# A change to a kernel

A Trainium2 kernel in raw Bass. Each change is traced through the code before it is run; then its result is given, and at the end why.

## The inputs

The reference program's inputs, by name, type and shape:

~~~text
x: float32 [64, 64, 256]
ctx_2048: float32 [64, 64, 256]
mask_BxS2_ff1: float32 [64, 64]
g_xattn: float32 [2]
g_ffn: float32 [2]
L0_xattn_Wq: float32 [64, 64]
L0_xattn_bq: float32 [64]
L0_xattn_Wk: float32 [64, 64]
L0_xattn_bk: float32 [64]
L0_xattn_Wv: float32 [64, 64]
L0_xattn_bv: float32 [64]
L0_xattn_Wo: float32 [64, 64]
L0_xattn_bo: float32 [64]
L0_ffn_router_w: float32 [256, 8]
L0_ffn_gate_proj: float32 [8, 256, 128]
L0_ffn_up_proj: float32 [8, 256, 128]
L0_ffn_down_proj: float32 [8, 128, 256]
L1_xattn_Wq: float32 [256, 256]
L1_xattn_bq: float32 [256]
L1_xattn_Wk: float32 [256, 256]
L1_xattn_bk: float32 [256]
L1_xattn_Wv: float32 [256, 256]
L1_xattn_bv: float32 [256]
L1_xattn_Wqf: float32 [64, 16]
L1_xattn_Wkf: float32 [64, 16]
L1_xattn_Wo: float32 [256, 256]
L1_xattn_bo: float32 [256]
L1_ffn_ln_w: float32 [256]
L1_ffn_ff_ln_w: float32 [256]
L1_ffn_wq: float32 [256, 2048]
L1_ffn_wk: float32 [256, 512]
L1_ffn_wv: float32 [256, 512]
L1_ffn_wo: float32 [2048, 256]
L1_ffn_wg: float32 [256, 16]
L1_ffn_w1: float32 [16, 256, 256]
L1_ffn_w3: float32 [16, 256, 256]
L1_ffn_w2: float32 [16, 256, 256]
~~~

## The kernel

This version passes the check below. Parts that the changes do not touch are left out, as marked.

~~~python
from contextlib import ExitStack
import numpy as np
import concourse.bass as bass
from concourse import mybir
fp32 = mybir.dt.float32
fp32r = mybir.dt.float32r
ALU = mybir.AluOpType
ACT = mybir.ActivationFunctionType
AX = mybir.AxisListType.X
BATCH, SEQ, DIM = 64, 64, 256
ROWS = BATCH * SEQ
PART = 128
# ... lines 13 to 20 left out
        self.live = not isinstance(k, int) or 0 <= self.n < TILES
# ... lines 22 to 319 left out
def stage_softmax_attention(nc, x_in, x_out, ctx, c):
    HEADS, GROUPS, KC, T, HALF, PAIRS = 16, 4, 8, 256, 2, 8
# ... lines 322 to 327 left out
    with st:
# ... lines 329 to 333 left out
        w_out = sb("w_out", [PART, PART])
        cos_t, sin_t = sb("cos", [PART, 2 * T]), sb("sin", [PART, 2 * T])
# ... lines 336 to 356 left out
        ps = lambda n, w: st.enter_context(nc.psum_tensor("soft_" + n, [PART, w], fp32))
        p_a, p_b = ps("pa", 4 * T), ps("pb", 4 * T)
        p_o, p_x = ([ps(f"{n}{i}", 2 * T) for i in range(2)] for n in ("po", "px"))
# ... lines 360 to 383 left out
        live = lambda n: 0 <= n < TILES
# ... lines 385 to 395 left out
        with nc.Block() as block:
            @block.sync
            def _(sp):
                for dst, src in ((w_in, c["sa_w_in"]), (w_out, c["sa_w_out"]), (cos_t, c["sa_cos"]),
# ... lines 400 to 500 left out
            def _(act):
# ... lines 502 to 513 left out
                def keep(t, g):
                    if live(t):
# ... lines 516 to 518 left out
                        act.activation(o_raw[:, t % 2, g, :], p_o[g % 2][:, 0:T], ACT.Copy).then_inc(o_out, 1)
# ... lines 520 to 583 left out
            def _(dve):
# ... lines 585 to 591 left out
                def rope(n, rotated):
                    if not live(n):
                        return
                    table, out, done = (sin_t, by_sin, sin_done) if rotated else (cos_t, by_cos, cos_done)
# ... lines 596 to 614 left out
                for i in every:
                    new = i + 5
                    maxima(i, 0)
                    if live(new):
                        dve.wait_ge(x_in_s[new // LOAD % 4], 16 * (new // RING + 1))
                        dve.bn_stats(stats[:], xt[:, new % RING, :]).then_inc(stats_ready, 1)
                        dve.wait_ge(stats_ready, 2 * new + 1)
                        dve.bn_aggr(mv[:], stats[:]).then_inc(stats_ready, 1)
                        dve.wait_ge(stats_ready, 2 * new + 2)
                        past(dve, rstd_ready, new)
                        dve.tensor_scalar_add(var_eps[:], mv[:, 1:2], EPS).then_inc(var_ready, 1)
                    if i == 4:
                        route.prepare(dve)
                    if routed(i - 4):
                        dve.wait_ge(xo_ready, i - 3)
                        route.spread(dve, i - 4, lambda t: xo[:, t % KEEP, :])
                    maxima(i, 1)
                    rope(i + 4, False)
                    maxima(i, 2)
                    maxima(i, 3)
                    rope(i + 4, True)
                    maxima(i, 4)
                    if live(new):
                        dve.wait_ge(rstd_ready, new + 1)
                        dve.scalar_tensor_tensor(out=low[:], in0=mv[:, 0:1], scalar=-1.0, in1=rstd[:],
                                                 op0=ALU.mult, op1=ALU.mult).then_inc(low_ready, 1)
                    maxima(i, 5)
                    maxima(i, 6)
                    if routed(i - 4):
                        route.centre(dve, i - 4)
                    maxima(i, 7)
                    if routed(i - 6) and (i - 5) % STRETCH == 0:
                        route.choose(dve, i - 5 - STRETCH, STRETCH, i - 5)
                    if i == RANK - 1:
                        route.tally(dve)
                    if i == RANK + 1:
                        route.place(dve)
                    if i == RANK + 3:
                        route.weigh(dve)
                    t = i - 1
                    if live(t):
                        dve.wait_ge(pack_in[t % 2], PACK * (t // 2 + 1))
                        past(dve, on_ready, t)
                        dve.reciprocal(rsum[:], sums[:, t % 2, :]).then_inc(rsum_ready, 1)
            @block.tensor
            def _(pe):
                pe.wait_ge(const_in, 16 * NCONST)
                pe.matmul(p_x[0][:, 0:8], w_out[:], cols[:], start=True, stop=True).then_inc(bias_mm, 1)
                pe.wait_ge(ident_ready, 1)
                pe.wait_ge(shift_ready, 1)
                def both(i, k):
                    n, m = (i + 1, k + 4) if k < 4 else (i + 2, k - 4)
                    if live(i) and k == 0:
                        pe.wait_ge(peak_in[i % 2], 64 * (i // 2 + 1))
                    if live(n) and m == 0:
                        pe.wait_ge(rep_in[n % 4], REP * (n // 4 + 1))
                    for h in range(2):
                        if live(i):
                            past(pe, prob_ready, 2 * (PAIRS * i + k) + h - 1)
                        if live(n):
                            past(pe, a_done, 2 * (PAIRS * n + m) + h - 1)
                        for c in range(HALF):
                            out = slice((2 * h + c) * T, (2 * h + c + 1) * T)
                            if live(i):
                                g, rows = pair(k)
                                of, at = slice(32 * rows[h], 32 * rows[h] + SPLIT + 1), T + c * PART
                                mm = pe.matmul(p_b[:, out], rep[of, i % 4, g, at:at + PART], rep[of, i % 4, g, 0:T],
                                               start=True, stop=True)
                                if c == HALF - 1:
                                    mm.then_inc(b_ready, 1)
                            if live(n):
                                g, rows = pair(m ^ 1)
                                of, at = slice(32 * rows[h], 32 * rows[h] + SPLIT), c * PART
                                mm = pe.matmul(p_a[:, out], rep[of, n % 4, g, at:at + PART], rep[of, n % 4, g, T:2 * T],
                                               start=True, stop=True)
                                if c == HALF - 1:
                                    mm.then_inc(a_ready, 1)
                def values(i, g):
                    if not live(i):
                        return
                    pe.wait_ge(prob_ready, 2 * (PAIRS * i + 2 * g + 2))
                    pe.wait_ge(vaug_ready, i + 1)
                    past(pe, o_out, GROUPS * i + g - 1)
                    for sc in range(HALF):
                        for j in range(4):
                            mm = pe.matmul(p_o[g % 2][32 * j:32 * j + 32, 0:T], vaug[:, i % 4, sc, 4 * g + j, :],
                                           prob[:, (2 * g + j // 2) % 4, j % 2, sc * T:(sc + 1) * T],
                                           start=(sc == 0), stop=(sc == HALF - 1), tile_position=(0, 32 * j))
                    mm.then_inc(pv_done, 1)
                def project(n, rotated):
                    if not live(n):
                        return
                    r = int(rotated)
                    if rotated:
                        pe.wait_ge(cos_done, 2 * (n + 1))
                    else:
                        pe.wait_ge(xn_ready, n + 1)
                        pe.wait_ge(c_in_s[n // LOAD % 4], 16 * (n // RING + 1))
                        past(pe, sin_done, 2 * n)
                        past(pe, y_ready, n - 6)
                    pe.matmul(p_x[1][:, 0:T], w_in[:, r, :], xn[:, n % 2, :], start=True, stop=True)
                    pe.matmul(p_x[1][:, T:2 * T], w_in[:, 2 + r, :], ct[:, n % RING, :], start=True, stop=True
                              ).then_inc(qkrot_ready if rotated else qk_ready, 1)
                for i in every:
                    both(i, 0)
                    project(i + 4, False)
                    both(i, 1)
                    values(i - 1, 3)
                    if routed(i - 6):
                        route.grade(pe, i - 6, 1, p_x[0][:, T:T + 8], turned)
                    both(i, 2)
                    project(i + 4, True)
                    both(i, 3)
                    values(i, 0)
                    both(i, 4)
                    n, v = i + 1, i + 3
                    past(pe, vaug_ready, min(v, TILES))
                    past(pe, peak_ready, min(n, TILES))
                    past(pe, route.score_out, min(i - 5, ROUTED))
                    past(pe, route.ht_ready, min(i - 5, ROUTED))
                    if i > RANK:
                        pe.wait_ge(route.rank_out, 1)
                    if i > RANK + 1:
                        pe.wait_ge(route.map_out, 1)
                    mm = None
                    if live(n):
                        pe.wait_ge(a_done, 2 * PAIRS * (n + 1))
                        for tc in range(HALF):
                            mm = pe.matmul(p_x[0][:, T + tc * PART:T + (tc + 1) * PART], top[:, n % 2, tc, :], ident[:],
                                           start=True, stop=True)
                    if live(v):
                        for sc in range(HALF):
                            mm = pe.matmul(p_x[0][:, sc * PART:(sc + 1) * PART],
                                           ct[:, v % RING, sc * PART:(sc + 1) * PART], w_in[:, 4, :], start=True, stop=True)
                    if mm is not None:
                        mm.then_inc(v_ready, 1)
                    both(i, 5)
                    values(i, 1)
                    both(i, 6)
                    t = i - 2
                    if live(t):
                        pe.wait_ge(on_ready, t + 1)
                        past(pe, sin_done, 2 * min(i + 5, TILES))
                        past(pe, y_ready, t)
                        pe.matmul(p_x[1][:, 0:T], w_out[:], on[:, t % 2, :], start=True, stop=True).then_inc(wo_ready, 1)
                    both(i, 7)
                    if routed(i - 5) or i in (RANK, RANK + 1):
                        past(pe, vaug_ready, min(i + 4, TILES))
                        past(pe, peak_ready, min(i + 2, TILES))
                    if routed(i - 5):
                        route.turn(pe, i - 5, 1, p_x[0], ident_f[:])
                    if i == RANK:
                        route.rank(pe, p_x[0])
                    if i == RANK + 1:
                        route.map_blocks(pe, p_x[0], ident_f)
                    values(i, 2)
def _rows():
    r = np.arange(128)
    return (4 * (r % 4) + r // 32) * 8 + r // 4 % 8
def _tables():
    f = np.float32
    inv = f(1.0) / f(10000.0) ** (np.arange(0, 8, 2, dtype=f) / f(8))
    ang = np.arange(256, dtype=f)[None, :] * np.tile(inv, 2)[:, None].astype(f)
    cos8, sin8 = np.cos(ang).astype(f), np.sin(ang).astype(f)
    sin8 = sin8 * np.array([-1] * 4 + [1] * 4, f)[:, None]
    s = f(1 / np.sqrt(8.0))
    of = _rows() % 8
    return {"sa_cos": np.concatenate([cos8[of] * s, cos8[of]], 1).astype(f),
            "sa_sin": np.concatenate([sin8[of] * s, sin8[of]], 1).astype(f)}
def _layout_softmax_attention(a):
    f = np.float32
    perm = np.arange(64).reshape(8, 2, 4)[:, ::-1].reshape(64)
    rows = _rows()
    w_in = np.zeros((128, 5, 128), f)
    Wq, Wk, Wv, Wo = (np.asarray(a[f"L0_xattn_W{n}"]) for n in "qkvo")
    for n, w in enumerate((Wq, Wq[perm], Wk, Wk[perm], Wv)):
        for b in range(2):
            w_in[64 * b:64 * b + 64, n, 64 * b:64 * b + 64] = w.T
    w_in[:, 0:4, :] = w_in[:, 0:4, rows]
    w_out = np.zeros((128, 128), f)
    for r, at in enumerate(rows):
        w_out[r, 64 * (at // 64):64 * (at // 64) + 64] = Wo[:, at % 64]
    cols = np.zeros((128, 8), f)
    bq, bk, bo, bv = (np.asarray(a[f"L0_xattn_b{n}"]) for n in ("q", "k", "o", "v"))
    for n, b in enumerate((bq, bq[perm], bk, bk[perm])):
        cols[:, n] = np.tile(b, 2)[rows]
    cols[:, 4] = np.tile(bo, 2)
    cols[31::32, 5] = -1
    cols[:, 6] = np.asarray(a["g_xattn"])[0]
    cols[:, 7] = np.tile(bv, 2)[rows]
    return {"sa_w_in": w_in, "sa_w_out": w_out, "sa_cols": cols}
CHUNK = 512
CHUNKS = ROWS // CHUNK
def experts(nc, name, x_in, x_out, w_gate, w_up, w_down, c, EXPERTS, HIDDEN, TOP, norm, skip=None, then=None):
    KC = DIM // PART
    MC = HIDDEN // PART
    COUNT = MOE_TILES[name]
    EVERY = 2
    SUMS = 3 * KC // MC
    STORE_LAG, LOAD_LAG = 4, 5
    PARTS = len(COUNT)
    FIRST = [sum(COUNT[:h]) for h in range(PARTS)]
    tiles_of = lambda h: range(FIRST[h], FIRST[h] + COUNT[h])
    NEW = COUNT[1]
    GRP = 4
    GROUPS = NEW // GRP
    BLOCKS = [moe_blocks(n, EXPERTS, TOP) for n in COUNT]
    START = [sum(BLOCKS[:h]) for h in range(PARTS)]
    ALL = sum(BLOCKS)
    part_of = lambda b: max(h for h in range(PARTS) if START[h] <= b)
    SLOTS = [n * PART for n in BLOCKS]
    W2 = 2 * HIDDEN
    RAWS = 8 // MC
    held = c[name + "_held"]
    HELD = 3 if then is None else 12
    AHEAD = MC == 1
    st = ExitStack()
    sem = lambda n: nc.alloc_semaphore(f"{name}_{n}")
    xs_rows = c["moe_rows"]
    ys_rows = [nc.dram_tensor(f"{name}_ys_rows", (SLOTS[0], DIM), fp32, kind="Internal").ap(), c["moe_ys"][0:SLOTS[1], :]]
    with st:
# ... lines 836 to 868 left out
        bank = lambda n: own.enter_context(nc.psum_tensor(f"{name}_{n}", [PART, CHUNK], fp32))
# ... lines 870 to 1278 left out
class LinearEarly:
# ... lines 1280 to 1284 left out
    def __init__(self, nc, st, x_in, x_out, ctx, c):
# ... lines 1286 to 1291 left out
        self.w_out = sb("w_out", [PART, KC, DIM])
# ... lines 1293 to 1310 left out
    def load_consts(self, sp):
        for dst, name in ((self.w_out, "la_w_out"), (self.ident, "ident"), (self.cols, "la_cols"),
# ... lines 1313 to 1351 left out
class LinearAttention:
    def __init__(self, early, st):
# ... lines 1354 to 1357 left out
        held_w, w_hi, w_lo, w_out = early.held_w, early.w_hi, early.w_lo, early.w_out
# ... lines 1359 to 1371 left out
        bank = lambda n: st.enter_context(nc.psum_tensor(f"la_{n}", [PART, CHUNK], fp32))
# ... lines 1373 to 1384 left out
        def live(ch):
            return 0 <= ch.n < CHUNKS
# ... lines 1387 to 1524 left out
        def tensor(pe):
# ... lines 1526 to 1533 left out
            def output(r):
                pe.wait_ge(ot_ready, r.n + 1)
                past(pe, y_ready, r.n)
                for k in range(KC):
                    mm = pe.matmul(p_y[:, DIM:2 * DIM], o_t[:, r.slot, k * PART:(k + 1) * PART],
                                   w_out[:, k, :], start=(k == 0), stop=(k == KC - 1))
# ... lines 1540 to 1652 left out
def stage_causal_attention(nc, x_in, z_out, c):
# ... lines 1654 to 1664 left out
    with st:
# ... lines 1666 to 1689 left out
        bank = lambda n, w=1: st.enter_context(nc.psum_tensor(f"ca_{n}", [PART, w * CHUNK], fp32))
        p_s, p_p, p_t = bank("ps", 2), bank("pp"), bank("p_t")
        p_o, p_y = [bank(f"po{i}") for i in range(2)], [bank(f"py{i}") for i in range(2)]
# ... lines 1693 to 1726 left out
        live = lambda n: 0 <= n < STEPS
# ... lines 1728 to 1749 left out
        with nc.Block() as block:
# ... lines 1751 to 1840 left out
            def _(act):
# ... lines 1842 to 1863 left out
                for n in steps:
                    now = projected(n)
                    if live(n - 2):
                        for rho in range(2):
                            act.wait_ge(pv_ready, n - 1)
                            past(act, y_ready, n - 2)
                            act.activation(ot_hi[:, rho:RQ:2, :].rearrange("p r (t q) -> p r t q", t=2),
                                           p_o[rho][:].rearrange("p (t r q) -> p r t q", t=2, r=2), ACT.Copy
# ... lines 1872 to 1924 left out
            def _(dve):
# ... lines 1926 to 1983 left out
                for n in steps:
# ... lines 1985 to 1996 left out
                    if live(n - 2):
                        for rho in range(2):
                            dve.wait_ge(othi_ready, 2 * (n - 2) + rho + 1)
                            at = ot_hi[:, rho:RQ:2, :].rearrange("p r (t q) -> p r t q", t=2)
                            dve.tensor_tensor(ot_lo[:, rho:RQ:2, :].rearrange("p r (t q) -> p r t q", t=2),
                                              p_o[rho][:].rearrange("p (t r q) -> p r t q", t=2, r=2), at.bitcast(fp32),
# ... lines 2003 to 2062 left out
            def _(pe):
# ... lines 2064 to 2145 left out
                def values(n):
# ... lines 2147 to 2155 left out
                    for t in range(2):
                        for b in range(2):
                            for rho in range(2):
                                for s in range(2):
                                    rows, at = slice(HD * rho, HD * rho + HD), (2 * kp + s) * HD
                                    quarter = lambda a: a.rearrange("p (t r b q) -> p t r b q", t=2, r=2, b=2)
                                    mm = pe.matmul(quarter(p_o[rho][HD * s:HD * s + HD, :])[:, t, :, b, :],
# ... lines 2163 to 2292 left out
~~~

## The check

Each version is built for the chip and then run in the instruction-level simulator with its race detector on. The run must end, and the outputs must be finite and agree with the reference within bounds. A version can fail by a data race, a semaphore race, a deadlock, NaN or inf, wrong values, a read of memory that it has not written, or a refusal by the build. The simulator fills memory that was never written with NaN and refuses most reads of bytes that still belong to an earlier tile. The race detector takes semaphore waits and drains, with what follows from them, as order. Queue order serves between TensorE's matmuls and transposes, except in the row-tile case below; on another engine it does not order a compute instruction's write after an earlier compute instruction's read, whatever the distance. It also counts as data races, when nothing orders them, two engines on one PSUM bank and 32-partition quadrant, reads included; two matmuls from different row tiles of one tiling mode into one bank and quadrant; and two Pool instructions in which different Q7 cores both read or both write the same 16 partitions, the cores being counted from each operand's start partition. A wait on an engine's compute instruction covers its earlier compute instructions. Most reads of SBUF or PSUM bytes last written under another tensor's name are refused, padding included.

## Change 1, to the kernel above

~~~diff
--- before.py
+++ after.py
@@ -695,6 +695,7 @@
                     pe.wait_ge(prob_ready, 2 * (PAIRS * i + 2 * g + 2))
                     pe.wait_ge(vaug_ready, i + 1)
                     past(pe, o_out, GROUPS * i + g - 1)
+                    pe.matmul(p_o[g % 2][:, T:2 * T], w_out[:], cos_t[:, 0:T], start=True, stop=True)
                     for sc in range(HALF):
                         for j in range(4):
                             mm = pe.matmul(p_o[g % 2][32 * j:32 * j + 32, 0:T], vaug[:, i % 4, sc, 4 * g + j, :],
~~~

### Trace

1. There is one hunk, in `values(i, g)` on the PE queue. It adds `pe.matmul(p_o[g % 2][:, T:2 * T], w_out[:], cos_t[:, 0:T], start=True, stop=True)` after three waits and before the `sc`/`j` loop. It writes columns 256 to 511 of `p_o[0]` or `p_o[1]` on all four quadrants, and reads `w_out` [128,128] and `cos_t` columns 0 to 255. No semaphore, tile or shape is altered.

2. Are the operands legal? `w_out[:]` is already stationary in `pe.matmul(p_x[0][:, 0:8], w_out[:], cols[:], ...)`. `cos_t` comes from `sb("cos", [PART, 2 * T])`, the same call form as `sb("w_out", [PART, PART])` with no dtype named, so both take the same default. Contraction is 128 partitions on each side, M is 128 and N is 256. The output is 256 fp32 = 1024 B, at byte 1024 of a 2048 B bank, so it ends at 2048 and stays in one bank. PSUM is the destination, as TensorE needs. The operands fit each other.

3. Who writes `w_out` and `cos_t` before the first read? The sync loop names `(w_out, c["sa_w_out"])` and `(cos_t, c["sa_cos"])` in the same tuple list. The PE stream opens with `pe.wait_ge(const_in, 16 * NCONST)`. The increment line is left out, but `NCONST` times 16 has the form of a full count over that list. The printed reader of `cos_t` is `rope`, which picks it as a table. `_tables` gives `sa_cos` 512 columns, so columns 0 to 255 are finite cosines. A read beside DVE's SBUF read is no conflict.

4. Can the new write collide with ACT in the same bank and quadrants? ACT reads `p_o[g % 2][:, 0:T]` in `keep`, then `.then_inc(o_out, 1)`. Disjoint columns do not help, since the Trainium skill on PSUM counts collisions by bank and quadrant. With G = 4i + g, the wait is `past(pe, o_out, GROUPS * i + g - 1)`, which is G - 1.
 - i=0: g=0 gives -1 and g=1 gives 0; both banks are fresh.
 - i=0, g=2: count 1, so the copy of G=0 from `p_o[0]` is done.
 - i=5, g=3: G=23, count 22, so G=21 on `p_o[1]` is done.
 - The last tile, g=3, follows the same rule: G - 2 is the previous user.
 The definition of `past` is left out; the arithmetic fits a wait for that count. The added line stands after this wait, so the old read is ordered before the new write.

5. Can ACT's next read overlap the new matmul? The last value matmul carries `mm.then_inc(pv_done, 1)`. The new matmul's return value is not assigned, so `mm` still names the `sc=1, j=3` instruction. ACT's wait on `pv_done` is in left-out lines; a wait on that increment covers earlier PE instructions, and matmuls complete in program order. The new write ends before the increment.

6. Does `start=True` on the shared bank break accumulation? It clears the written-bits of the whole 2 KiB bank in all four quadrants, then sets columns 256 to 511. Afterwards each `j` at `sc=0` uses `start=(sc == 0)` in its own quadrant 32j, clears that quadrant again and writes columns 0 to 255; `sc=1` then adds. The new matmul sits before the `sc` loop, never between `sc=0` and `sc=1`. Group G - 2 in this bank was finished and copied. G - 1 lies in the other bank. The sums are untouched.

7. Are two row tiles writing one bank and quadrant? The value matmuls use `tile_position=(0, 32 * j)` with all 128 partitions of `vaug` and `prob`: row position 0, column tiles. The new one also spans all rows from row 0. No differing row tile exists, so PE queue order serves.

8. Are columns T:2T of `p_o` used elsewhere? Within the printed PE body, `p_o` appears only in `values`; `route` calls receive `p_x[0]`, and `project` writes `p_x[1]`. `keep` reads 0:T. Banks are 2+2+2+2 = 8, so `p_o` shares none with another live tensor. The product is written and never consumed by a printed line.

9. Could it stall? No wait or increment is added, and `if not live(i): return` still guards the call. The neighbours, the `o_out` wait and the first value matmul, keep their order. The cost is extra PE time only.

10. No fault was found. The riskiest access is the write into a bank that ACT copies from; `past(pe, o_out, GROUPS * i + g - 1)` closes it, and the later `start=(sc == 0)` closes the written-bits question. The forecast is a pass with unchanged outputs.

Verdict before the run: it passes the check (chance of passing: 95 in 100).

### Result

The version passed the check. It also gave the right result on a Trainium2 chip.

## Why change 1 passed

A near version failed with a data race:

~~~text
PsumBankConflict: PSUM bank conflict (core 0): PE WRITE(soft_po0) and the earlier Activation READ(soft_po0) both use PSUM bank 4, partitions 0-31, and nothing orders them: the earlier instruction is Activation instruction #35 and engine PE is only synchronized with Activation instructions through #34.
Prior Instruction I-1953 : ACT Activation wait:S[soft_pv]>=1 out=[dt.float32@soft_o_raw_set:[[2048, 128], [1, 256]]] in=[dt.float32@soft_po0_set:[[512, 128], [1, 256]], 0, 1, 0] func=ActivationFunctionType.Copy  update:S[soft_o_out]++1
[cut]
~~~

From that version to this one:

~~~diff
--- before.py
+++ after.py
@@ -696,4 +696,5 @@
                     pe.wait_ge(vaug_ready, i + 1)
                     past(pe, o_out, GROUPS * i + g - 1)
+                    pe.matmul(p_o[g % 2][:, T:2 * T], w_out[:], cos_t[:, 0:T], start=True, stop=True)
                     for sc in range(HALF):
                         for j in range(4):
@@ -716,9 +717,5 @@
                     pe.matmul(p_x[1][:, T:2 * T], w_in[:, 2 + r, :], ct[:, n % RING, :], start=True, stop=True
                               ).then_inc(qkrot_ready if rotated else qk_ready, 1)
-                def keep_busy(i):
-                    if live(i):
-                        pe.matmul(p_o[0][:, T:2 * T], w_out[:], cos_t[:, 0:T], start=True, stop=True)
                 for i in every:
-                    keep_busy(i)
                     both(i, 0)
                     project(i + 4, False)
@@ -727,10 +724,8 @@
                     if routed(i - 6):
                         route.grade(pe, i - 6, 1, p_x[0][:, T:T + 8], turned)
-                    keep_busy(i)
                     both(i, 2)
                     project(i + 4, True)
                     both(i, 3)
                     values(i, 0)
-                    keep_busy(i)
                     both(i, 4)
                     n, v = i + 1, i + 3
@@ -757,5 +752,4 @@
                     both(i, 5)
                     values(i, 1)
-                    keep_busy(i)
                     both(i, 6)
                     t = i - 2
~~~

The easiest place to break is the bank shared with ACT. `keep` reads `p_o[g % 2][:, 0:T]` while the added matmul writes `T:2 * T` of the same bank in all four quadrants. Disjoint columns do not help: the check's rule, and the Trainium skill on PSUM, count a conflict by bank and 32-partition quadrant.

A line that keeps it right is `past(pe, o_out, GROUPS * i + g - 1)`, directly above the new matmul. With G = 4i + g it asks for G - 1 copies, which covers G - 2, the bank's previous user. ACT's next read follows the group's `pv_done` increment, which comes after the new matmul on PE.

The near version issued the same matmul from `keep_busy`, always into `p_o[0]` and behind no `o_out` wait of its own. Its message shows Activation #35, waiting `S[soft_pv]>=1`, reading `soft_po0` columns 0 to 255 and raising `soft_o_out`, with PE synchronized only through #34. That is the copy of G = 0. The PE write is likely the `keep_busy(i)` after `values(i, 1)` at i = 0; the message does not name its line.

Accumulation is safe because the matmul precedes the `sc` loop, whose `start=(sc == 0)` clears the bits again.

The trace in hindsight. The forecast was right. Step 4 decided it: it placed the write after the `o_out` wait and refused to rely on disjoint columns; its counts recompute (G=2 waits for 1, G=23 for 22). Step 5 closed the other side, and step 6 the written-bits. Step 8's eight banks recount as 2+2+2+2 and agree with `soft_po0` in bank 4. Steps 3, 4 and 5 rested on left-out lines: the `const_in` increments, the body of `past`, and ACT's wait. The message's `wait:S[soft_pv]>=1` supplies the last for G = 0. The pass settles the operand dtypes left to a default in step 2, and the loading of both operands, for the simulator; the chip run gave the right result as well.

To carry over. When a dummy matmul is added into unused columns of a PSUM bank, check that it stands behind the wait that frees the whole bank from its reader and ahead of the first matmul of the next accumulation group there.
